# A change to a kernel

A Trainium2 kernel in Tile for eight cores. Each change is traced through the code before it is run; then its result is given, and at the end why.

## The inputs

The reference program's inputs, by name, type and shape, before any split over the cores:

~~~text
x: bfloat16 [2, 256, 56, 56]
L0_conv_w_g: bfloat16 [8, 16, 256]
L0_conv_b_g: bfloat16 [8, 16]
L0_conv_w_theta: bfloat16 [8, 16, 256]
L0_conv_b_theta: bfloat16 [8, 16]
L0_conv_w_phi: bfloat16 [8, 16, 256]
L0_conv_b_phi: bfloat16 [8, 16]
L0_conv_w_out: bfloat16 [256, 128]
L0_conv_b_out: bfloat16 [256]
L0_conv_gamma: bfloat16 [256]
L0_conv_beta: bfloat16 [256]
L0_conv_running_mean: bfloat16 [256]
L0_conv_running_var: bfloat16 [256]
L1_attn_W_attn: bfloat16 [256, 768]
L1_attn_W_proj: bfloat16 [256, 256]
L1_ffn_gate_w: bfloat16 [256, 8]
L1_ffn_gate_b: bfloat16 [8]
L1_ffn_W1: bfloat16 [8, 256, 512]
L1_ffn_b1: bfloat16 [8, 512]
L1_ffn_W2: bfloat16 [8, 512, 256]
L1_ffn_b2: bfloat16 [8, 256]
~~~

## The kernel

This version passes the check below.

~~~python
from contextlib import ExitStack
import concourse.bass as bass
from concourse import mybir, masks
BF = mybir.dt.bfloat16
F32 = mybir.dt.float32
I32 = mybir.dt.int32
ACT = mybir.ActivationFunctionType
ALU = mybir.AluOpType
AX = mybir.AxisListType
R8 = [list(range(8))]
N = 3136
NC = 1568
NR = 196
NT = 392
QB = 392
NE = 8
def input_shard_spec():
    return {}
def kernel(tc, ins, outs):
    nc = tc.nc
    out = outs[0]
    with ExitStack() as es:
        cst = es.enter_context(tc.sbuf_pool(name="cst", bufs=1))
        wk = es.enter_context(tc.sbuf_pool(name="wk", bufs=2))
        pS = es.enter_context(tc.psum_pool(name="pS", bufs=3))
        pA = es.enter_context(tc.psum_pool(name="pA", bufs=1))
        def misc(shape, dt=F32):
            return pS.tile(shape, dt, name="m", tag="S")
        def wide():
            return pS.tile([128, 2, 512], F32, name="S", tag="S")
        ident = cst.tile([128, 128], BF, name="ident")
        masks.make_identity(nc, ident[:])
        warm = cst.tile([128, 512], BF, name="warm")
        nc.vector.memset(warm[:], 0.0)
        ones = cst.tile([128, 128], BF, name="ones")
        nc.vector.memset(ones[:], 1.0 / 256)
        one = cst.tile([98, 128], BF, name="one")
        nc.vector.memset(one[:], 1.0)
        e5 = cst.tile([128, 1], F32, name="e5")
        nc.vector.memset(e5[:], 1e-5)
        rows = cst.tile([44, 128], BF, name="rows")
        nc.vector.memset(rows[:], 0.0)
        pid_sp = nc.sync.partition_id()
        pid_act = nc.scalar.partition_id()
        nat = {}
        for nm in ("phi", "g", "theta"):
            nat[nm] = cst.tile([128, 257], BF, name="n_" + nm)
        nc.sync.dma_start(out=nat["phi"][:, 0:256], in_=ins["L0_conv_w_phi"].rearrange("g d c -> (g d) c"))
        nc.scalar.dma_start(out=nat["g"][:, 0:256], in_=ins["L0_conv_w_g"].rearrange("g d c -> (g d) c"))
        brow = cst.tile([98, 256], BF, name="brow")
        for j, nm in enumerate(("phi", "g")):
            (nc.sync, nc.scalar)[j].dma_start(out=brow[:, 128 * j:128 * j + 128],
                              in_=ins["L0_conv_b_" + nm].rearrange("g d -> (g d)").unsqueeze(0).to_broadcast([98, 128]))
        x_sb = cst.tile([128, 2, 2, NT], BF, name="x_sb")
        xv = ins["x"].rearrange("b (k p) h w -> p k b (h w)", p=128)
        for c in range(2):
            for k in range(2):
                eng, pid = ((nc.sync, pid_sp), (nc.scalar, pid_act))[k]
                eng.dma_start(out=x_sb[:, c, k].rearrange("p (b t) -> p b t", b=2),
                              in_=xv[:, k, :, bass.ds(pid * NR + NC * c, NR)])
        nc.scalar.preload_act_table_set("natural_log_exp_and_others")
        nc.sync.dma_start(out=nat["theta"][:, 0:256], in_=ins["L0_conv_w_theta"].rearrange("g d c -> (g d) c"))
        wout = cst.tile([128, 2, 128], BF, name="wout")
        nc.sync.dma_start(out=wout[:], in_=ins["L0_conv_w_out"].rearrange("(k p) d -> p k d", p=128))
        vecs = ["L0_conv_b_out", "L0_conv_gamma", "L0_conv_beta", "L0_conv_running_mean", "L0_conv_running_var"]
        for i, nm in enumerate(vecs):
            nc.gpsimd.dma_start(out=rows[2 * i:2 * i + 2, :], in_=ins[nm].rearrange("(k p) -> k p", p=128))
        nc.gpsimd.dma_start(out=rows[10:11, :], in_=ins["L0_conv_b_theta"].rearrange("g d -> (g d)").unsqueeze(0))
        nc.gpsimd.dma_start(out=rows[12:44, :], in_=ins["L1_ffn_b1"].rearrange("e (c p) -> (e c) p", p=128))
        wat = cst.tile([128, 2, 768], BF, name="wat")
        nc.sync.dma_start(out=wat[:], in_=ins["L1_attn_W_attn"].rearrange("(k p) n -> p k n", p=128))
        wpr = cst.tile([64, 4, 256], BF, name="wpr")
        nc.sync.dma_start(out=wpr[:], in_=ins["L1_attn_W_proj"].rearrange("(h d) n -> d h n", d=64))
        gw = cst.tile([128, 2, 8], BF, name="gw")
        gb = cst.tile([98, 8], BF, name="gb")
        b2 = cst.tile([8, 256], BF, name="b2")
        nc.sync.dma_start(out=b2[:], in_=ins["L1_ffn_b2"][:, :])
        W1 = cst.tile([128, NE, 2, 512], BF, name="W1")
        W2 = cst.tile([128, NE, 4, 256], BF, name="W2")
        bd = cst.tile([128, 128], BF, name="bd")
        nc.gpsimd.memset(bd[:], 1.0)
        bdv = bd[:].rearrange("p (g d) -> p g d", d=16)
        nc.gpsimd.affine_select(out=bdv, in_=bdv, pattern=[[-16, 8], [0, 16]], base=0, channel_multiplier=1,
                                compare_op=ALU.is_ge, fill=0.0)
        nc.gpsimd.affine_select(out=bdv, in_=bdv, pattern=[[16, 8], [0, 16]], base=15, channel_multiplier=-1,
                                compare_op=ALU.is_ge, fill=0.0)
        Va = cst.tile([128, 25, 128], BF, name="Va")
        nc.gpsimd.memset(Va[:, :, 64:128], 1.0)
        tie = cst.tile([98, 8], F32, name="tie")
        for e in range(NE):
            nc.vector.memset(tie[:, e:e + 1], -1e-6 * e)
        wt = misc([128, 512])
        for i in range(8):
            nc.tensor.matmul(wt[:], lhsT=warm[:, 0:128], rhs=warm[:], start=True, stop=True)
        WT = cst.tile([128, 2, 256], BF, name="WT")
        for k in range(2):
            for j, nm in enumerate(("phi", "g")):
                pt = misc([128, 128], BF)
                nc.tensor.transpose(pt[:], nat[nm][:, 128 * k:128 * k + 128], ident[:])
                nc.vector.tensor_copy(WT[:, k, 128 * j:128 * j + 128], pt[:])
        Mc = cst.tile([128, 2, 16], F32, name="Mc")
        pg = cst.tile([98, 2, 2, 2, 256], BF, name="pg")
        for c in range(2):
            for b in range(2):
                pp = wide()
                for t in range(2):
                    o = NR * b + 98 * t
                    for k in range(2):
                        nc.tensor.matmul(pp[0:98, t, 0:256], lhsT=x_sb[:, c, k, o:o + 98], rhs=WT[:, k],
                                         start=(k == 0), stop=(k == 1))
                nc.vector.tensor_add(pg[:, b, c], pp[0:98, :, 0:256], brow[:].unsqueeze(1).to_broadcast([98, 2, 256]))
        for b in range(2):
            pm = misc([128, 128])
            for t in range(4):
                nc.tensor.matmul(pm[:], lhsT=pg[:, b, t // 2, t % 2, 0:128], rhs=pg[:, b, t // 2, t % 2, 128:256],
                                 start=(t == 0), stop=(t == 3))
            mm = wk.tile([128, 128], F32, name="mm")
            nc.vector.tensor_mul(mm[:], pm[:], bd[:])
            nc.vector.reduce_sum(Mc[:, b], mm[:].rearrange("p (g d) -> p d g", d=16), axis=AX.X)
        Mall = cst.tile([128, 8, 32], F32, name="Mall")
        with tc.collective(replica_groups=R8, shared_outs=[Mall[:]], sems=1) as cc:
            inc = cc.remote_dma_broadcast_einops(Mall[:], Mc[:].rearrange("p b d -> p (b d)"), remote_sem=cc.sems[0],
                                                 repeat="R p f -> S p R f")
            cc.wait_inc(cc.sems[0], inc, acquire=[Mall[:]])
        pt = misc([128, 44], BF)
        nc.tensor.transpose(pt[:], rows[:], ident[0:44, 0:44])
        cols = cst.tile([128, 44], F32, name="cols")
        nc.vector.tensor_copy(cols[:], pt[:])
        bout, gam, bet, rm, rv = (cols[:, 2 * i:2 * i + 2] for i in range(5))
        b1T = cols[:, 12:44]
        nc.vector.tensor_copy(nat["theta"][:, 256:257], cols[:, 10:11])
        inv = cst.tile([128, 2], F32, name="inv")
        nc.scalar.activation(inv[:], rv, ACT.Ln, bias=e5[:])
        nc.scalar.activation(inv[:], inv[:], ACT.Exp, scale=-0.5)
        nc.vector.tensor_mul(inv[:], inv[:], gam)
        cb = cst.tile([128, 2], F32, name="cb")
        nc.vector.tensor_sub(cb[:], bout, rm)
        nc.vector.tensor_mul(cb[:], cb[:], inv[:])
        nc.vector.tensor_add(cb[:], cb[:], bet)
        woT = cst.tile([128, 256], BF, name="woT")
        for k in range(2):
            nc.vector.tensor_scalar_mul(wout[:, k], wout[:, k], inv[:, k:k + 1])
            pt = misc([128, 128], BF)
            nc.tensor.transpose(pt[:], wout[:, k], ident[:])
            nc.vector.tensor_copy(woT[:, 128 * k:128 * k + 128], pt[:])
        wac = cst.tile([128, 2, 768], BF, name="wac")
        cen = cst.tile([128, 2, 128], BF, name="cen")
        nc.vector.tensor_sub(cen[:, 0], ident[:], ones[:])
        nc.vector.tensor_scalar_mul(cen[:, 1], ones[:], -1.0)
        for o in range(2):
            pw = wide()
            for s, w in ((0, 512), (1, 256)):
                for k in range(2):
                    nc.tensor.matmul(pw[:, s, 0:w], lhsT=cen[:, (o + k) % 2], rhs=wat[:, k, 512 * s:512 * s + w],
                                     start=(k == 0), stop=(k == 1))
            nc.scalar.copy(wac[:, o, 0:512].rearrange("p (h s d) -> p s h d", s=2, d=64),
                           pw[:, 0].rearrange("p (s h d) -> p s h d", s=2, d=64))
            nc.scalar.copy(wac[:, o, 512:768], pw[:, 1, 0:256])
        Ms = cst.tile([128, 32], F32, name="Ms")
        nc.vector.reduce_sum(Ms[:], Mall[:].rearrange("p r f -> p f r"), axis=AX.X)
        AT, bz, T1 = [], [], []
        for b in range(2):
            Mbd = wk.tile([128, 8, 16], BF, name="Mbd")
            nc.vector.scalar_tensor_tensor(out=Mbd[:], in0=bdv, scalar=1.0 / N,
                                           in1=Ms[:, 16 * b:16 * b + 16].unsqueeze(1).to_broadcast([128, 8, 16]),
                                           op0=ALU.mult, op1=ALU.mult)
            p1 = misc([128, 257])
            nc.tensor.matmul(p1[:], lhsT=Mbd[:].rearrange("p g d -> p (g d)"), rhs=nat["theta"][:], start=True, stop=True)
            T1.append(wk.tile([128, 257], BF, name="T1"))
            (nc.scalar.copy, nc.vector.tensor_copy)[b](T1[b][:], p1[:])
        for b in range(2):
            p2 = wide()
            at = wk.tile([128, 2, 256], BF, name="AT")
            for k in range(2):
                nc.tensor.matmul(p2[:, k, 0:256], lhsT=T1[b][:, 128 * k:128 * k + 128], rhs=woT[:], start=True, stop=True)
                (nc.scalar.copy, nc.vector.tensor_copy)[k](at[:, k], p2[:, k, 0:256])
            pb = misc([128, 2])
            for k in range(2):
                nc.tensor.matmul(pb[:, k:k + 1], lhsT=woT[:, 128 * k:128 * k + 128], rhs=T1[b][:, 256:257],
                                 start=True, stop=True)
            bb = wk.tile([128, 2], F32, name="bz")
            nc.vector.tensor_add(bb[:], pb[:], cb[:])
            AT.append(at)
            bz.append(bb)
        z = cst.tile([128, 2, 2, NT], BF, name="z")
        qk = cst.tile([128, 2, 8, NR], BF, name="qk")
        vT = cst.tile([64, 2, 8, NR], BF, name="vT")
        kq = cst.tile([128, N], BF, name="kq")
        qkf = qk[:].rearrange("p c r t -> p (c r t)")
        vTf = vT[:].rearrange("p c r t -> p (c r t)")
        def moments(src):
            sq = wk.tile([128, 2, NT], BF, name="sq")
            nc.vector.tensor_mul(sq[:], src, src)
            return sq
        def head(c):
            for o in range(2):
                pz = misc([128, NT])
                for b in range(2):
                    for k in range(2):
                        nc.tensor.matmul(pz[:, NR * b:NR * b + NR], lhsT=AT[b][:, k, 128 * o:128 * o + 128],
                                         rhs=x_sb[:, c, k, NR * b:NR * b + NR], start=(k == 0), stop=False)
                    nc.tensor.matmul(pz[:, NR * b:NR * b + NR], lhsT=ident[:], rhs=x_sb[:, c, o, NR * b:NR * b + NR],
                                     start=False, stop=True)
                for b in range(2):
                    bs = slice(NR * b, NR * b + NR)
                    nc.scalar.activation(z[:, c, o, bs], pz[:, bs], ACT.Relu, bias=bz[b][:, o:o + 1])
            yield
            sq = moments(z[:, c])
            pm = wide()
            for k in range(2):
                nc.tensor.matmul(pm[:, 0, 0:NT], lhsT=ones[:], rhs=z[:, c, k], start=(k == 0), stop=(k == 1))
            for k in range(2):
                nc.tensor.matmul(pm[:, 1, 0:NT], lhsT=ones[:], rhs=sq[:, k], start=(k == 0), stop=(k == 1))
            yield
            m2 = wk.tile([128, NT], F32, name="m2", bufs=1)
            nc.scalar.activation(m2[:], pm[:, 0, 0:NT], ACT.Square)
            va = wk.tile([128, NT], F32, name="va", bufs=1)
            nc.vector.tensor_sub(va[:], pm[:, 1, 0:NT], m2[:])
            nc.vector.tensor_scalar_max(va[:], va[:], 0.0)
            nc.scalar.activation(va[:], va[:], ACT.Ln, bias=e5[:])
            rs = wk.tile([128, NT], (BF, F32)[c], name="rs%d" % c, bufs=1)
            nc.scalar.activation(rs[:], va[:], ACT.Exp, scale=-0.5)
            yield
            qk_o = wk.tile([128, 8, NR], BF, name="qk_o")
            v_o = wk.tile([64, 8, NR], BF, name="v_o")
            qk_ov = qk_o[:].rearrange("p (b h) t -> p h b t", b=2)
            v_ov = v_o[:].rearrange("p (b h) t -> p h b t", b=2)
            rsv = rs[:].rearrange("p (b t) -> p b t", b=2)
            if c == 0:
                raw = wk.tile([128, 4, NT], BF, name="raw", bufs=1)
                raw2 = wk.tile([64, 4, NT], BF, name="raw2", bufs=1)
            for h in range(4):
                pq = [misc([128, NT]), pA.tile([128, NT], F32, name="a", tag="a%d" % (h % 2))][(h % 2) if c == 0 else 0]
                for k in range(2):
                    nc.tensor.matmul(pq[:], lhsT=wac[:, k, 128 * h:128 * h + 128], rhs=z[:, c, k], start=(k == 0), stop=(k == 1))
                if c == 0:
                    nc.scalar.copy(raw[:, h], pq[:])
                else:
                    nc.vector.tensor_mul(qk_ov[:, h], pq[:].rearrange("p (b t) -> p b t", b=2), rsv)
                    yield
            for h2 in range(2):
                pv = misc([128, NT])
                for k in range(2):
                    nc.tensor.matmul(pv[:], lhsT=wac[:, k, 512 + 128 * h2:640 + 128 * h2], rhs=z[:, c, k],
                                     start=(k == 0), stop=(k == 1))
                for u in range(2):
                    ps = slice(64 * u, 64 * u + 64)
                    if c == 0:
                        nc.vector.tensor_copy(raw2[:, 2 * h2 + u], pv[ps])
                    else:
                        nc.vector.tensor_mul(v_ov[:, 2 * h2 + u], pv[ps].rearrange("p (b t) -> p b t", b=2), rsv[ps])
                if c == 1:
                    yield
            if c == 0:
                for h in range(4):
                    nc.vector.tensor_mul(qk_ov[:, h], raw[:, h].rearrange("p (b t) -> p b t", b=2), rsv)
                for h in range(4):
                    (nc.gpsimd, nc.vector)[h % 2].tensor_mul(v_ov[:, h], raw2[:, h].rearrange("p (b t) -> p b t", b=2), rsv[0:64])
            with tc.collective(replica_groups=R8, shared_outs=[qk[:, c], vT[:, c]], sems=2) as cc:
                inc1 = cc.remote_dma_broadcast_einops(qk[:, c], qk_o[:], remote_sem=cc.sems[0],
                                                      rearrange="R p S f -> S p R f")
                inc2 = cc.remote_dma_broadcast_einops(vT[:, c], v_o[:], remote_sem=cc.sems[1],
                                                      rearrange="R p S f -> S p R f")
                cc.wait_inc(cc.sems[0], inc1, acquire=[qk[:, c]])
                cc.wait_inc(cc.sems[1], inc2, acquire=[vT[:, c]])
        def prep_kq(c):
            for i in range(4):
                sl = slice(NC * c + QB * i, NC * c + QB * i + QB)
                nc.vector.tensor_copy(kq[0:64, sl], qkf[64:128, sl])
                nc.vector.tensor_copy(kq[64:128, sl], qkf[0:64, sl])
        def prep_v(c):
            js = range(0, 13) if c == 0 else range(12, 25)
            end = NC * (c + 1)
            for j0 in range(js[0], js[-1] + 1, 8):
                nj = min(8, js[-1] + 1 - j0)
                pv = misc([128, 8, 64], BF)
                for j in range(j0, j0 + nj):
                    w = min(128, end - 128 * j)
                    nc.tensor.transpose(pv[0:w, j - j0, :], vTf[:, 128 * j:128 * j + w], ident[0:64, 0:64])
                full = nj if 128 * (j0 + nj) <= end else nj - 1
                nc.vector.tensor_copy(Va[:, j0:j0 + full, 0:64], pv[:, 0:full])
                if full < nj:
                    nc.vector.tensor_copy(Va[0:w, j, 0:64], pv[0:w, full])
                yield
        den = {}
        pend = []
        LAG = 3
        def flush(n):
            while len(pend) > n:
                pend.pop(0)()
        worst = cst.tile([128, 4], F32, name="worst")
        def row_max(i):
            mrow = wk.tile([1, QB], BF, name="mrow")
            for t in range(4):
                mx = wk.tile([98, 8], F32, name="mx")
                for kb in range(i + 1):
                    ps = misc([98, QB])
                    nc.tensor.matmul(ps[:], lhsT=qkf[0:64, QB * i + 98 * t:QB * i + 98 * t + 98],
                                     rhs=kq[0:64, QB * kb:QB * kb + QB], start=True, stop=True)
                    if kb < i:
                        nc.vector.reduce_max(mx[:, kb:kb + 1], ps[:], axis=AX.X)
                    else:
                        sd = wk.tile([98, QB], F32, name="d")
                        nc.vector.tensor_copy(sd[:], ps[:])
                        nc.gpsimd.affine_select(out=sd[:], in_=sd[:], pattern=[[-1, QB]], base=98 * t,
                                                channel_multiplier=1, compare_op=ALU.is_ge, fill=-3e38)
                        nc.vector.reduce_max(mx[:, kb:kb + 1], sd[:], axis=AX.X)
                m1 = wk.tile([98, 1], F32, name="m1")
                nc.vector.reduce_max(m1[:], mx[:, 0:i + 1], axis=AX.X)
                m2 = wk.tile([98, 1], BF, name="mneg")
                nc.vector.tensor_scalar_mul(m2[:], m1[:], -1.0)
                pt = misc([1, 98], BF)
                nc.tensor.transpose(pt[:], m2[:], ident[0:98, 0:98])
                nc.vector.tensor_copy(mrow[:, 98 * t:98 * t + 98], pt[:])
            return mrow
        def attend(i, y_o, hook=None, when=(), mrow=None):
            q0 = QB * i
            nk = (q0 + QB + 127) // 128
            diag = list(range(max(q0 // 128, 2), nk))
            order = [j for j in (0, 1) if j < nk] + diag + [j for j in range(2, nk) if j not in diag]
            st = dict(acc=None, cA=0, cB=0)
            def group(grp):
                S = wide()
                P = wk.tile([128, 2, QB], BF, name="P", bufs=5)
                lo = [max(0, 128 * j - q0) for j in grp]
                ws = [128 if j < nk - 1 else 32 * (1 + i // 4) for j in grp]
                for u, j in enumerate(grp):
                    side = u if mrow is None else 0
                    a, b = (qkf, kq) if side else (kq, qkf)
                    hs = slice(64 * side, 64 * side + 64)
                    nc.tensor.matmul(S[0:ws[u], u, lo[u]:QB], lhsT=a[hs, 128 * j:128 * j + ws[u]],
                                     rhs=b[hs, q0 + lo[u]:q0 + QB], start=True, stop=(mrow is None))
                    if mrow is not None:
                        nc.tensor.matmul(S[0:ws[u], u, lo[u]:QB], lhsT=one[0:1, 0:ws[u]], rhs=mrow[0:1, lo[u]:QB],
                                         start=False, stop=True)
                if max(lo) == 0 and min(ws) == 128:
                    nc.scalar.activation(P[:, 0:len(grp)], S[:, 0:len(grp), 0:QB], ACT.Exp, scale=0.125)
                else:
                    for u, j in enumerate(grp):
                        nc.scalar.activation(P[0:ws[u], u, lo[u]:], S[0:ws[u], u, lo[u]:QB], ACT.Exp, scale=0.125)
                for u, j in enumerate(grp):
                    w, c0, d1 = ws[u], lo[u], min(QB, 128 * j + 127 - q0)
                    if d1 > c0:
                        nc.gpsimd.affine_select(out=P[0:w, u, c0:d1], in_=P[0:w, u, c0:d1], pattern=[[1, d1 - c0]],
                                                base=q0 + c0 - 128 * j, channel_multiplier=-1,
                                                compare_op=ALU.is_ge, fill=0.0)
                def products():
                    if st["acc"] is None:
                        st["acc"] = [pA.tile([128, QB], F32, name="a", tag="a%d" % u) for u in range(2)]
                    acc = st["acc"]
                    for u, j in enumerate(grp):
                        w, c0 = ws[u], lo[u]
                        nc.tensor.matmul(acc[0][:, c0:], lhsT=Va[0:min(w, 64), j, :], rhs=P[0:min(w, 64), u, c0:],
                                         start=(st["cA"] == 0), stop=(st["cA"] == nk - 1), skip_group_check=True)
                        st["cA"] += 1
                        if w == 128:
                            nc.tensor.matmul(acc[1][:, c0:], lhsT=Va[64:128, j, :], rhs=P[64:128, u, c0:],
                                             start=(st["cB"] == 0), stop=(st["cB"] == nk - 2), skip_group_check=True)
                            st["cB"] += 1
                return products
            def finish():
                acc = st["acc"]
                u = i % 2
                tmp = wk.tile([128, QB], F32, name="tmp")
                nc.vector.tensor_copy(tmp[:], acc[0][:])
                if u == 0:
                    den["den"] = wk.tile([128, QB], F32, name="den")
                    den["num"] = []
                nc.vector.tensor_add(tmp[:], tmp[:], acc[1][:])
                nc.gpsimd.tensor_copy(den["den"][64 * u:64 * u + 64], tmp[64:128])
                den["num"].append(tmp)
                if u == 1:
                    den["rc"] = rc = wk.tile([128, QB], F32, name="rc")
                    den["last"] = normalise(dict(den))
            def normalise(den):
                rc = den["rc"]
                for v in range(4):
                    cs = slice(98 * v, 98 * v + 98)
                    nc.vector.reciprocal(rc[:, cs], den["den"][:, cs])
                    yield
                nc.vector.tensor_tensor_reduce(out=den["den"][:], in0=den["den"][:], in1=rc[:], scale=1.0, scalar=0.0, op0=ALU.add,
                                               op1=ALU.max, accum_out=worst[:, i // 2:i // 2 + 1])
                for v in range(2):
                    r = 2 * ((i - 1 + v) % 4)
                    eng = nc.vector if i == 7 or v == 1 else nc.gpsimd
                    eng.tensor_mul(y_o[:, r:r + 2, :], den["num"][v][0:64].rearrange("p (s t) -> p s t", s=2),
                                   rc[64 * v:64 * v + 64].rearrange("p (s t) -> p s t", s=2))
            for g0 in range(0, nk, 2):
                pv = group(order[g0:g0 + 2])
                last = g0 + 2 >= nk
                def run(pv=pv, last=last):
                    pv()
                    if last:
                        finish()
                pend.append(run)
                flush(LAG)
                for _ in range(when.count(g0 // 2) if when else 0):
                    next(hook, None)
        y = cst.tile([64, 2, 8, NR], BF, name="y")
        def send_y(c, y_o):
            with tc.collective(replica_groups=R8, shared_outs=[y[:, c]], sems=1) as cc:
                inc = cc.remote_dma_broadcast_einops(y[:, c], y_o[:], remote_sem=cc.sems[0],
                                                     rearrange="R p S f -> S p R f")
                cc.wait_inc(cc.sems[0], inc, acquire=[y[:, c]])
        t2 = cst.tile([128, 2, 2, NT], BF, name="t2")
        xn = cst.tile([128, 2, 2, NT], BF, name="xn")
        cwT = cst.tile([8, 2, NT], BF, name="cwT")
        cwd = [nc.dram_tensor("cwd%d" % c, [8, NT], BF) for c in range(2)]
        cwb = cst.tile([128, 2, 8, NT], BF, name="cwb")
        gwc = cst.tile([128, 2, 17], BF, name="gwc")
        def gate_weights():
            nc.vector.tensor_copy(gwc[:, :, 16], ones[:, 0:2])
            nc.vector.tensor_add(tie[:], tie[:], gb[:])
            for o in range(2):
                pg_ = misc([128, 8])
                for k in range(2):
                    nc.tensor.matmul(pg_[:], lhsT=cen[:, (o + k) % 2], rhs=gw[:, k], start=(k == 0), stop=(k == 1))
                nc.vector.tensor_copy(gwc[:, o, 0:8], pg_[:])
                nc.vector.tensor_sub(gwc[:, o, 8:16], pg_[:], gwc[:, o, 0:8])
        def rsqrt(v, shape):
            yv = wk.tile(shape, F32, name="nw")
            t = wk.tile(shape, F32, name="nt")
            nc.vector.tensor_single_scalar(yv[:].bitcast(I32), v[:].bitcast(I32), 1, op=ALU.arith_shift_right)
            nc.vector.tensor_scalar(out=yv[:].bitcast(I32), in0=yv[:].bitcast(I32), scalar1=-1.0, scalar2=float(0x5f3759df),
                                    op0=ALU.mult, op1=ALU.add)
            for _ in range(3):
                nc.vector.tensor_mul(t[:], yv[:], yv[:])
                nc.vector.scalar_tensor_tensor(out=t[:], in0=t[:], scalar=-0.5, in1=v[:], op0=ALU.mult, op1=ALU.mult)
                nc.vector.scalar_tensor_tensor(out=yv[:], in0=t[:], scalar=1.5, in1=yv[:], op0=ALU.add, op1=ALU.mult)
            return yv
        def post(c):
            pz = wide()
            for o in range(2):
                for h in range(4):
                    nc.tensor.matmul(pz[:, o, 0:NT].rearrange("p (b t) -> p b t", b=2), lhsT=wpr[:, h, 128 * o:128 * o + 128],
                                     rhs=y[:, c, h:h + 5:4, :], start=(h == 0), stop=(h == 3))
                nc.vector.tensor_add(t2[:, c, o], pz[:, o, 0:NT], z[:, c, o])
            sq = moments(t2[:, c])
            yield
            pl = misc([98, 4, 18])
            for t in range(4):
                ts = slice(98 * t, 98 * t + 98)
                for k in range(2):
                    nc.tensor.matmul(pl[:, t, 0:17], lhsT=t2[:, c, k, ts], rhs=gwc[:, k], start=(k == 0), stop=(k == 1))
                for k in range(2):
                    nc.tensor.matmul(pl[:, t, 17:18], lhsT=sq[:, k, ts], rhs=ones[:, 0:1], start=(k == 0), stop=(k == 1))
            st = wk.tile([98, 4, 18], F32, name="st")
            nc.vector.tensor_copy(st[:], pl[:])
            va = wk.tile([98, 4], F32, name="var")
            nc.vector.tensor_mul(va[:], st[:, :, 16], st[:, :, 16])
            nc.vector.tensor_sub(va[:], st[:, :, 17], va[:])
            nc.vector.tensor_scalar(out=va[:], in0=va[:], scalar1=0.0, scalar2=1e-5, op0=ALU.max, op1=ALU.add)
            rs = rsqrt(va, [98, 4])
            dg = wk.tile([98, 4, 98], BF, name="dg")
            for t in range(4):
                nc.vector.tensor_scalar_mul(dg[:, t], ident[0:98, 0:98], rs[:, t:t + 1])
            lg = wk.tile([98, 4, 8], F32, name="lg")
            nc.vector.tensor_add(lg[:], st[:, :, 0:8], st[:, :, 8:16])
            nc.vector.tensor_mul(lg[:], lg[:], rs[:].unsqueeze(2).to_broadcast([98, 4, 8]))
            nc.vector.tensor_add(lg[:], lg[:], tie[:].unsqueeze(1).to_broadcast([98, 4, 8]))
            m8 = wk.tile([98, 4, 8], F32, name="m8")
            for t in range(4):
                nc.vector.max(m8[:, t], lg[:, t])
            mask = wk.tile([98, 4, 8], F32, name="mask")
            nc.vector.tensor_tensor(out=mask[:], in0=lg[:], in1=m8[:, :, 1:2].to_broadcast([98, 4, 8]), op=ALU.is_ge)
            nc.vector.tensor_sub(lg[:], lg[:], m8[:, :, 0:1].to_broadcast([98, 4, 8]))
            yield
            ex = wk.tile([98, 4, 8], F32, name="ex")
            if c == 0:
                nc.scalar.activation(ex[:], lg[:], ACT.Exp)
            else:
                th = wk.tile([98, 4, 8], F32, name="th")
                nc.scalar.activation(th[:], lg[:], ACT.Tanh, scale=0.5)
                nc.vector.tensor_scalar(out=ex[:], in0=th[:], scalar1=-1.0, scalar2=1.0, op0=ALU.mult, op1=ALU.add)
                nc.vector.reciprocal(ex[:], ex[:])
                nc.vector.scalar_tensor_tensor(out=ex[:], in0=th[:], scalar=1.0, in1=ex[:], op0=ALU.add, op1=ALU.mult)
            sm = wk.tile([98, 4], F32, name="sm")
            nc.vector.reduce_sum(sm[:], ex[:], axis=AX.X)
            nc.vector.reciprocal(sm[:], sm[:])
            nc.vector.tensor_mul(ex[:], ex[:], mask[:])
            cw = wk.tile([98, 4, 8], BF, name="cw")
            nc.vector.tensor_mul(cw[:], ex[:], sm[:].unsqueeze(2).to_broadcast([98, 4, 8]))
            yield
            pt = misc([8, 4, 98], BF)
            for t in range(4):
                nc.tensor.transpose(pt[:, t], cw[:, t], ident[0:98, 0:98])
            nc.vector.tensor_copy(cwT[:, c], pt[:].rearrange("p t n -> p (t n)"))
            nc.sync.dma_start(out=cwd[c][:, :], in_=cwT[:, c])
            nc.sync.dma_start(out=cwb[:, c].rearrange("p e t -> p (e t)"),
                              in_=cwd[c][:, :].rearrange("e t -> (e t)").unsqueeze(0).to_broadcast([128, 8 * NT]))
            px = wide()
            for k in range(2):
                nc.tensor.matmul(px[:, 0, 0:NT], lhsT=ones[:], rhs=t2[:, c, k], start=(k == 0), stop=(k == 1))
            for t in range(4):
                nc.tensor.matmul(px[:, 1, 98 * t:98 * t + 98], lhsT=one[:], rhs=dg[:, t], start=True, stop=True)
            for k in range(2):
                d = wk.tile([128, NT], F32, name="d")
                nc.vector.tensor_sub(d[:], t2[:, c, k], px[:, 0, 0:NT])
                nc.vector.tensor_mul(xn[:, c, k], d[:], px[:, 1, 0:NT])
        allr = [cst.tile([128, 2, 2, 8, NR], BF, name="allr%d" % c) for c in range(2)]
        ov = out.rearrange("b (k p) h w -> p b k (h w)", p=128)
        def experts(c, o0, n, tag, hook=None, when=()):
            sl = slice(o0, o0 + n)
            if tag == "a":
                acc = [pA.tile([128, NT], F32, name="a", tag="a%d" % o) for o in range(2)]
            else:
                aw = wide()
                acc = [aw[:, o, 0:NT] for o in range(2)]
            for o in range(2):
                nc.tensor.matmul(acc[o][:, 0:n], lhsT=b2[:, 128 * o:128 * o + 128], rhs=cwT[:, c, sl], start=True, stop=False)
            def second(e, c2, hh):
                last = e == NE - 1 and c2 == 1
                for u, o in (((0, 0), (1, 0), (0, 1), (1, 1)) if last else ((0, 0), (0, 1), (1, 0), (1, 1))):
                    nc.tensor.matmul(acc[o][:, 0:n], lhsT=W2[:, e, 2 * c2 + u, 128 * o:128 * o + 128], rhs=hh[:, u, 0:n],
                                     start=False, stop=(last and u == 1))
            prev = []
            for e in range(NE):
                for c2 in range(2):
                    pf = wide()
                    for u in range(2):
                        q = 2 * c2 + u
                        for k in range(2):
                            nc.tensor.matmul(pf[:, u, 0:n], lhsT=W1[:, e, k, 128 * q:128 * q + 128], rhs=xn[:, c, k, sl],
                                             start=(k == 0), stop=(k == 1))
                    hh = wk.tile([128, 2, NT], BF, name="hh", bufs=4)
                    for u in range(2):
                        q = 4 * e + 2 * c2 + u
                        nc.scalar.activation(hh[:, u, 0:n], pf[:, u, 0:n], ACT.Gelu, bias=b1T[:, q:q + 1])
                    nc.vector.tensor_mul(hh[:, :, 0:n], hh[:, :, 0:n], cwb[:, c, e, sl].unsqueeze(1).to_broadcast([128, 2, n]))
                    prev.append((e, c2, hh))
                    if len(prev) > 2:
                        second(*prev.pop(0))
                    if 2 * e + c2 in when:
                        next(hook, None)
            for p in prev:
                second(*p)
            bs = range(o0 // NR, (o0 + n) // NR)
            snd = wk.tile([128, 2, NT], BF, name="snd")
            for o in range(2):
                nc.vector.tensor_add(snd[:, o, 0:n], acc[o][:, 0:n], t2[:, c, o, sl])
            with tc.collective(replica_groups=R8, shared_outs=[allr[c][:, b] for b in bs], sems=2 * len(bs)) as cc:
                incs = []
                for i, b in enumerate(bs):
                    for k in range(2):
                        incs.append(cc.remote_dma_broadcast_einops(
                            allr[c][:, b, k], snd[:, k, NR * i:NR * i + NR], remote_sem=cc.sems[2 * i + k],
                            repeat="R p f -> S p R f"))
                for i, b in enumerate(bs):
                    for k in range(2):
                        cc.wait_inc(cc.sems[2 * i + k], incs[2 * i + k], acquire=[allr[c][:, b, k]])
            for b in bs:
                for k in range(2):
                    nc.sync.dma_start(out=ov[:, b, k, NC * c:NC * c + NC], in_=allr[c][:, b, k].rearrange("p r t -> p (r t)"))
        for _ in head(0):
            pass
        def keep_warm(src, n):
            pd = pA.tile([128, NT], F32, name="a", tag="a1")
            for _ in range(n):
                nc.tensor.matmul(pd[:], lhsT=ones[:], rhs=src, start=True, stop=True)
        h1 = head(1)
        next(h1)
        prep_kq(0)
        next(h1)
        keep_warm(z[:, 0, 0], 8)
        keep_warm(z[:, 1, 1], 6)
        y_o = [wk.tile([64, 8, NR], BF, name="y_o") for c in range(2)]
        def early():
            yield from prep_v(0)
            yield from h1
        e1 = early()
        attend(0, y_o[0], e1, (0, 0, 1))
        attend(1, y_o[0], e1, (0, 1, 2, 3))
        attend(2, y_o[0], e1, (0, 1, 3, 4))
        def late():
            for _ in e1:
                pass
            yield
            yield from den["last"]
            yield
            prep_kq(1)
            yield
        attend(3, y_o[0], late(), (0, 1, 2, 3, 4, 5, 5))
        def exchange():
            for _ in prep_v(1):
                pass
            yield
            yield from den["last"]
            yield
            send_y(0, y_o[0])
            nc.vector.tensor_copy(gw[0:1, 0, 0:1], y[0:1, 0, 0, 0:1])
            nc.vector.tensor_copy(gb[0:1, 0:1], y[0:1, 0, 0, 0:1])
            nc.sync.dma_start(out=gw[:], in_=ins["L1_ffn_gate_w"].rearrange("(k p) n -> p k n", p=128))
            nc.sync.dma_start(out=gb[:], in_=ins["L1_ffn_gate_b"][:].unsqueeze(0).to_broadcast([98, 8]))
            nc.vector.tensor_copy(W1[0:1, :, 0, 0], y[0:1, 0, :, 0])
            nc.vector.tensor_copy(W2[0:1, :, 0, 0], y[0:1, 0, :, 0])
            for e in range(NE):
                nc.sync.dma_start(out=W1[:, e], in_=ins["L1_ffn_W1"][e].rearrange("(k p) n -> p k n", p=128))
                nc.sync.dma_start(out=W2[:, e], in_=ins["L1_ffn_W2"][e].rearrange("(k p) n -> p k n", p=128))
            yield
        attend(4, y_o[1], exchange(), (0, 3, 4, 5, 6, 7, 7))
        p0 = post(0)
        attend(5, y_o[1], p0, (9,))
        def middle():
            gate_weights()
            yield
            yield from p0
        p1 = middle()
        attend(6, y_o[1], p1, (1, 2, 7, 10))
        for _ in p1:
            pass
        attend(7, y_o[1], den["last"], (1, 2, 3, 4, 5))
        flush(0)
        def hidden():
            yield from den["last"]
            send_y(1, y_o[1])
            with tc.collective(replica_groups=R8, shared_outs=[wall[:]], sems=1) as cc:
                inc = cc.remote_dma_broadcast_einops(wall[:], worst[:], remote_sem=cc.sems[0], repeat="R p f -> S p R f")
                cc.wait_inc(cc.sems[0], inc, acquire=[wall[:]])
            yield
            yield from post(1)
        wall = cst.tile([128, 8, 4], F32, name="wall")
        experts(0, 0, NT, "a", hidden(), (0, 1, 2, 3, 4, 6, 7, 11, 13))
        experts(1, 0, NR, "m")
        experts(1, NR, NR, "a")
        wm = wk.tile([128, 1], F32, name="wm")
        nc.vector.reduce_max(wm[:], wall[:].rearrange("p r f -> p (r f)"), axis=AX.X)
        wf = wk.tile([1, 1], F32, name="wf")
        nc.vector.tensor_max(wf[:], wm[0:1], wm[64:65])
        flag = cst.tile([1, 1], I32, name="flag")
        nc.vector.tensor_single_scalar(flag[:], wf[:], 1e25, op=ALU.is_gt)
        redo = nc.values_load(flag[0:1, 0:1], min_val=0, max_val=1)
        with tc.If(redo > 0):
            for c in range(2):
                yr = wk.tile([64, 8, NR], BF, name="y_o")
                for i in range(4 * c, 4 * c + 4):
                    attend(i, yr, mrow=row_max(i))
                    if i % 2:
                        flush(0)
                        for _ in den["last"]:
                            pass
                send_y(c, yr)
            for c in range(2):
                for _ in post(c):
                    pass
                experts(c, 0, NT, "a")
~~~

## The check

Each version is built for the chip and then run in the instruction-level simulator with its race detector on. The run must end, and the outputs must be finite and agree with the reference within bounds. A version can fail by a data race, a semaphore race, a deadlock, NaN or inf, wrong values, a read of memory that it has not written, or a refusal by the build. The simulator fills memory that was never written with NaN and refuses most reads of bytes that still belong to an earlier tile. Tile gives a tile its slot at its first write; tiles of one tag take their slots in the order in which the code first writes them, while other ready work may be reordered; a deadlock over slots is found when the kernel is built. The race detector takes semaphore waits and drains, with what follows from them, as order. Queue order serves between TensorE's matmuls and transposes, except in the row-tile case below; on another engine it does not order a compute instruction's write after an earlier compute instruction's read, whatever the distance. It also counts as data races, when nothing orders them, two engines on one PSUM bank and 32-partition quadrant, reads included; two matmuls from different row tiles of one tiling mode into one bank and quadrant; and two Pool instructions in which different Q7 cores both read or both write the same 16 partitions, the cores being counted from each operand's start partition. A wait on an engine's compute instruction covers its earlier compute instructions. Most reads of SBUF or PSUM bytes last written under another tensor's name are refused, padding included.

## Change 1, to the kernel above

~~~diff
--- before.py
+++ after.py
@@ -217,6 +217,7 @@
             va = wk.tile([128, NT], F32, name="va", bufs=1)
             nc.vector.tensor_sub(va[:], pm[:, 1, 0:NT], m2[:])
             nc.vector.tensor_scalar_max(va[:], va[:], 0.0)
+            yield
             nc.scalar.activation(va[:], va[:], ACT.Ln, bias=e5[:])
             rs = wk.tile([128, NT], (BF, F32)[c], name="rs%d" % c, bufs=1)
             nc.scalar.activation(rs[:], va[:], ACT.Exp, scale=-0.5)
@@ -227,8 +228,8 @@
             v_ov = v_o[:].rearrange("p (b h) t -> p h b t", b=2)
             rsv = rs[:].rearrange("p (b t) -> p b t", b=2)
             if c == 0:
-                raw = wk.tile([128, 4, NT], BF, name="raw", bufs=1)
-                raw2 = wk.tile([64, 4, NT], BF, name="raw2", bufs=1)
+                raw = wk.tile([128, 4, NT], BF, name="raw", tag="y_o")
+                raw2 = wk.tile([64, 4, NT], BF, name="raw2", tag="y_o")
             for h in range(4):
                 pq = [misc([128, NT]), pA.tile([128, NT], F32, name="a", tag="a%d" % (h % 2))][(h % 2) if c == 0 else 0]
                 for k in range(2):
@@ -361,7 +362,7 @@
             def finish():
                 acc = st["acc"]
                 u = i % 2
-                tmp = wk.tile([128, QB], F32, name="tmp")
+                tmp = wk.tile([128, QB], F32, name="tmp", bufs=4)
                 nc.vector.tensor_copy(tmp[:], acc[0][:])
                 if u == 0:
                     den["den"] = wk.tile([128, QB], F32, name="den")
@@ -530,7 +531,7 @@
                     prev.append((e, c2, hh))
                     if len(prev) > 2:
                         second(*prev.pop(0))
-                    if 2 * e + c2 in when:
+                    for _ in range(when.count(2 * e + c2) if when else 0):
                         next(hook, None)
             for p in prev:
                 second(*p)
@@ -557,58 +558,55 @@
             pd = pA.tile([128, NT], F32, name="a", tag="a1")
             for _ in range(n):
                 nc.tensor.matmul(pd[:], lhsT=ones[:], rhs=src, start=True, stop=True)
+        order = es.enter_context(ExitStack())
+        order.enter_context(tc.manual_schedule(engines={mybir.EngineType.PE, mybir.EngineType.Activation,
+                                                        mybir.EngineType.DVE, mybir.EngineType.Pool}))
+        def chain(*parts):
+            for p in parts:
+                if callable(p):
+                    p()
+                else:
+                    for _ in p:
+                        yield
+            yield
         h1 = head(1)
         next(h1)
+        keep_warm(z[:, 0, 0], 6)
         prep_kq(0)
         next(h1)
-        keep_warm(z[:, 0, 0], 8)
         keep_warm(z[:, 1, 1], 6)
-        y_o = [wk.tile([64, 8, NR], BF, name="y_o") for c in range(2)]
-        def early():
-            yield from prep_v(0)
-            yield from h1
-        e1 = early()
-        attend(0, y_o[0], e1, (0, 0, 1))
-        attend(1, y_o[0], e1, (0, 1, 2, 3))
-        attend(2, y_o[0], e1, (0, 1, 3, 4))
-        def late():
-            for _ in e1:
-                pass
-            yield
+        next(h1)
+        y_o = [wk.tile([64, 8, NR], BF, name="y_o", tag="y_o") for c in range(2)]
+        for _ in prep_v(0):
+            pass
+        attend(0, y_o[0], h1, (1,))
+        attend(1, y_o[0], h1, (0, 1, 2, 3))
+        attend(2, y_o[0], h1, (0, 1, 3))
+        def run(gen):
+            def go():
+                for _ in gen() if callable(gen) else gen:
+                    pass
+            return go
+        def last():
             yield from den["last"]
-            yield
-            prep_kq(1)
-            yield
-        attend(3, y_o[0], late(), (0, 1, 2, 3, 4, 5, 5))
-        def exchange():
-            for _ in prep_v(1):
-                pass
-            yield
-            yield from den["last"]
-            yield
+        attend(3, y_o[0], chain(last(), lambda: prep_kq(1), (None,), run(lambda: prep_v(1))),
+               (0, 1, 2, 3, 4, 5, 6))
+        def weights():
             send_y(0, y_o[0])
-            nc.vector.tensor_copy(gw[0:1, 0, 0:1], y[0:1, 0, 0, 0:1])
-            nc.vector.tensor_copy(gb[0:1, 0:1], y[0:1, 0, 0, 0:1])
+            nc.gpsimd.tensor_copy(gw[0:1, 0, 0:1], y[0:1, 0, 0, 0:1])
+            nc.gpsimd.tensor_copy(gb[0:1, 0:1], y[0:1, 0, 0, 0:1])
+            nc.gpsimd.tensor_copy(W1[0:1, :, 0, 0], y[0:1, 0, :, 0])
+            nc.gpsimd.tensor_copy(W2[0:1, :, 0, 0], y[0:1, 0, :, 0])
             nc.sync.dma_start(out=gw[:], in_=ins["L1_ffn_gate_w"].rearrange("(k p) n -> p k n", p=128))
             nc.sync.dma_start(out=gb[:], in_=ins["L1_ffn_gate_b"][:].unsqueeze(0).to_broadcast([98, 8]))
-            nc.vector.tensor_copy(W1[0:1, :, 0, 0], y[0:1, 0, :, 0])
-            nc.vector.tensor_copy(W2[0:1, :, 0, 0], y[0:1, 0, :, 0])
             for e in range(NE):
                 nc.sync.dma_start(out=W1[:, e], in_=ins["L1_ffn_W1"][e].rearrange("(k p) n -> p k n", p=128))
                 nc.sync.dma_start(out=W2[:, e], in_=ins["L1_ffn_W2"][e].rearrange("(k p) n -> p k n", p=128))
-            yield
-        attend(4, y_o[1], exchange(), (0, 3, 4, 5, 6, 7, 7))
+        attend(4, y_o[1], last(), (3, 4, 5, 6, 7))
         p0 = post(0)
-        attend(5, y_o[1], p0, (9,))
-        def middle():
-            gate_weights()
-            yield
-            yield from p0
-        p1 = middle()
-        attend(6, y_o[1], p1, (1, 2, 7, 10))
-        for _ in p1:
-            pass
-        attend(7, y_o[1], den["last"], (1, 2, 3, 4, 5))
+        attend(5, y_o[1], chain(weights, (None,), p0), (3, 9))
+        attend(6, y_o[1], chain(gate_weights, (None,), p0), (2, 3, 10))
+        attend(7, y_o[1], chain(p0, last()), (1, 3, 4, 5, 6, 7))
         flush(0)
         def hidden():
             yield from den["last"]
@@ -619,9 +617,10 @@
             yield
             yield from post(1)
         wall = cst.tile([128, 8, 4], F32, name="wall")
-        experts(0, 0, NT, "a", hidden(), (0, 1, 2, 3, 4, 6, 7, 11, 13))
+        experts(0, 0, NT, "a", hidden(), (0, 1, 1, 2, 2, 5, 7, 10, 11))
         experts(1, 0, NR, "m")
         experts(1, NR, NR, "a")
+        order.close()
         wm = wk.tile([128, 1], F32, name="wm")
         nc.vector.reduce_max(wm[:], wall[:].rearrange("p r f -> p (r f)"), axis=AX.X)
         wf = wk.tile([1, 1], F32, name="wf")
@@ -631,7 +630,7 @@
         redo = nc.values_load(flag[0:1, 0:1], min_val=0, max_val=1)
         with tc.If(redo > 0):
             for c in range(2):
-                yr = wk.tile([64, 8, NR], BF, name="y_o")
+                yr = wk.tile([64, 8, NR], BF, name="y_o", tag="y_o")
                 for i in range(4 * c, 4 * c + 4):
                     attend(i, yr, mrow=row_max(i))
                     if i % 2:
~~~

### Trace

1. Hunks in order.
 - `head` gains a `yield` between the clamp of `va` and the Ln.
 - `raw` and `raw2` move from single-buffer tags to tag `y_o`.
 - `tmp` gets `bufs=4`.
 - The `experts` hook runs `when.count(...)` times.
 - The middle part enters `tc.manual_schedule` for PE, ACT, DVE and Pool. `keep_warm` moves, `h1` advances three times before attention, and `prep_v(0)` runs whole.
 - Hooks are rebuilt with `chain`, `last` and `weights`. Four marker copies move from DVE to Pool.
 - `experts(0)` gets new hook positions and `order.close()` follows the experts.
 - `yr` names tag `y_o` explicitly.

2. Steps of `head(1)`. The yields follow z, the moment matmuls, the clamp (new), `rs`, four pq stages and two pv stages; call 11 runs the collective. Three calls precede attention. `attend(0)` has nk = 519//128 = 4, so groups 0 and 1, and gives call 4. `attend(1)` has nk = 7, groups 0..3, and gives calls 5–8. `attend(2)` has nk = 10, groups 0..4, and gives calls 9, 10 and 11. So qk and vT of half 1 are exchanged at group 3 of `attend(2)`. `pm` is last read by `tensor_sub` before the new yield, so no PSUM slot is held across it.

3. Are the half-1 keys and values ready for `attend(4)`? `attend(3)` has nk = 13, groups 0..6. Its chain spends groups 0–3 on four reciprocals. Group 4 does the tail of `normalise` and `prep_kq(1)`, then yields at `(None,)`. Group 5 runs both blocks of `prep_v(1)`. Both precede `attend(4)`. `prep_v(1)` rewrites `Va[:, 12]`; the group holding j=12 in `attend(3)` is group 2, whose products are popped at group 5 before the hook. The rewrite gives the same values on rows 0:32 and Tile tracks the write after the read. Closed.

4. Does `last()` take the right generator? `yield from den["last"]` is evaluated at the first next. With LAG 3, the finish of `attend(k)` runs at group 2 of `attend(k+1)`. In `attend(3)` at group 0, `den["last"]` is from `attend(1)`. In `attend(4)` the first call is at group 3, after the finish of 3 at group 2; five calls at 3..7 take four yields and the tail, and nk = 16 gives groups 0..7. In `attend(7)` the call at group 1 ends `p0` and starts the generator of `attend(5)`, set at group 2 of `attend(6)`. Its tail runs at group 6. `hidden` starts after `flush(0)` and gets that of 7. `dict(den)` keeps the old tiles for each.

5. Does a fixed order deadlock on slots? In program order it is enough that a new first write finds the old tile's last use already printed.
 - `tmp`: the tile of `attend(2)` is written at group 2 of `attend(3)`, while both tiles of 0/1 live until group 4. Two buffers would block here; four hold.
 - `den`: pair 2/3 is opened while pair 0/1 lives, which is two of two. The next is opened at group 2 of `attend(5)`, after pair 2/3 ended in `attend(4)`. `rc` needs fewer: each is first written after the pair before has ended.
 - `P`: three pending plus one new is four of five.
 - `hh`: at most three waiting, of four.
 - Tag S: every `misc` or `wide` tile in a hook is read out before its yield (`pl` into `st`, `px` into `xn`). `aw` of tag "m" holds one of three for an expert pass.
 - `a0`/`a1`: both `keep_warm` calls precede the first products, and `experts(0)` follows `flush(0)`.

6. Tag `y_o` has two slots of 3136 bytes (4·392·2 and 8·196·2). First writes come in the order `raw`, `raw2`, `y_o[0]`, `y_o[1]`. Are the first two dead? Their last readers are the `c == 0` multiplies, printed before `head(0)` sends. `raw2` is read by Pool and `y_o[1]` is first written by Pool; is that write ordered after that read? The check says that off TensorE queue order does not order a compute instruction's write after an earlier compute instruction's read, so queue order is not enough. But the Pool multiply takes `rc`, whose reciprocal on DVE took `den`, written by a later Pool copy. That wait covers the earlier reads.

7. Could `send_y` read bytes still named `raw`? For i=1, r is 0 and 2; for i=3, r is 4 and 6. Each writes two rows, so all eight rows of partitions 0:64 are written before `send_y(0)` at group 3 of `attend(5)`. Half 1 fills the same rows with i=5 and 7, and `hidden` finishes 7 before `send_y(1)`.

8. The Pool marker copies: `gw`, `gb`, `W1`, `W2` and `y` are SBUF, and the Trainium skill bars GPSIMD only from PSUM. All operands start at partition 0 with one partition, so only core 0 has data. Shapes are [1,1] and [1,8] on both sides. `send_y` acquires `y[:, 0]` before the reads, and the weight DMAs over the marked bytes are dependencies Tile records. Pool may stall until the exchange lands, but each core issues its send before that read, so no cycle forms.

9. `post(0)`: it starts at group 9 of `attend(5)` after the send. `gate_weights` is at group 2 of `attend(6)`, after the `gb` and `gw` loads. Logits, which need `gwc`, are at group 3, exp at group 10, the rest at group 1 of `attend(7)`. `experts(0)` then has `xn` and `cwT`.

10. `hidden` at (0,1,1,2,2,5,7,10,11): four yields, then the tail, `send_y(1)` and `wall` at the second 2, then four stages of `post(1)` at 5, 7, 10 and 11. Indices run to 15, so `post(1)` ends before `experts(1)`. `when.count` honours the doubles.

11. Names: `order`, `last` and `run` are reassigned locally inside `attend`, so the outer ones are not captured. `(None,)` iterates once. SBUF shrinks: 6272 bytes of raw tiles go and 3136 of `tmp` come. How `manual_schedule` treats collective instructions is not printed.

12. Weighing: no read precedes its writer and no slot cycle appears in program order. The riskiest new access is the Pool write of `y_o[1]` into the slot of `raw2`, closed by the reciprocal that waits on the Pool copies into `den`. The slot count most exposed to the fixed order, `tmp`, is closed by `bufs=4`. The forecast is a pass, with residual doubt about the pinned schedule.

Verdict before the run: it passes the check (chance of passing: 79 in 100).

### Result

The version passed the check.

## Why change 1 passed

A near version read memory that it had not written, or went out of bounds:

~~~text
concourse.bass_interp.WorkerFailure: Worker process crashed during simulation: 1 (exit code 1), 4 (exit code 1), 6 (exit code 1), 7 (exit code 1), 8 (exit code 1)
Worker 1 raised RuntimeError: Attempt to read data for sbuf tensor cwT_328 (id: 57) accessed memory that's uninitialized
(The other workers' errors are in this exception's `raised`, and on stderr.)
~~~

From that version to this one:

~~~diff
--- before.py
+++ after.py
@@ -532,5 +532,5 @@
                     if len(prev) > 2:
                         second(*prev.pop(0))
-                    if 2 * e + c2 in when:
+                    for _ in range(when.count(2 * e + c2) if when else 0):
                         next(hook, None)
             for p in prev:
~~~

The change gives `experts(0, 0, NT, "a", hidden(), (0, 1, 1, 2, 2, 5, 7, 10, 11))` a schedule with doubled positions. `hidden()` needs all nine advances: four reciprocal stages of `normalise`, its tail with `send_y(1, y_o[1])` and the `wall` collective, then four parts of `post(1)`. The last part writes `cwT[:, c]`, `cwb` and `xn` for c = 1.

`for _ in range(when.count(2 * e + c2) if when else 0):` makes 1 and 2 count twice: 1 + 2 + 2 + 1 + 1 + 1 + 1 = 9.

The near version keeps `if 2 * e + c2 in when:`, which fires once per distinct value: 0, 1, 2, 5, 7, 10, 11, seven advances. The fifth then comes at 7, and parts one and two of `post(1)` at 10 and 11. Its last two parts never run, so half 1 of `cwT` is never written. `experts(1, 0, NR, "m")` opens with `rhs=cwT[:, c, sl]`, which is the read the message names ("sbuf tensor cwT_328 ... uninitialized").

The rule is from the message and the check: a matmul whose `rhs` is unwritten memory is refused. A Python generator left unfinished emits no later instruction.

On a chip. No chip run of this version is shown, and a pass in the simulator leaves that open.

The trace in hindsight. Step 10 decided it: it counts the nine advances and says "`when.count` honours the doubles", the exact line the near version lacks. It did not spell out the missing `cwT` write that would follow without it.

Step 2 holds: "`attend(2)` has nk = 10, groups 0..4, and gives calls 9, 10 and 11". (784 + 392 + 127) // 128 = 10 and the call numbers hold, and its list of yields gives ten stages (z, moments, clamp, `rs`, four pq, two pv), so call 11 does run the collective. 

The pass settles step 12's doubt about the pinned schedule for the simulator. Step 11 says how `manual_schedule` treats collective instructions is not printed; that stays unshown.

To carry over. When a hook schedule gains repeated positions, check that the consuming loop counts repeats, and that the advances reach the generator's last writes before the code that reads them.
